# A change to a kernel

A Trainium2 kernel in Tile. Each change is traced through the code before it is run; then its result is given, and at the end why.

## The inputs

From the reference program:

~~~python
kernel_name = 'mk_adaln_ffn_d1_seqx_r2_033c92'
~~~

The reference program's inputs, by name, type and shape:

~~~text
x: float32 [32, 128, 2048]
condB_codebook: float32 [32]
L0_cond_weight: float32 [2048, 2048]
L0_cond_scale_log: float32 [2048, 16, 1]
L0_cond_lora_A: float32 [64, 2048]
L0_cond_lora_B: float32 [2048, 64]
L0_ffn_W_base: float32 [2048, 2048]
L0_ffn_b_base: float32 [2048]
L0_ffn_A_w: float32 [16, 2048]
L0_ffn_B_w: float32 [2048, 16]
L0_ffn_router_w: float32 [8, 2048]
L0_ffn_cores: float32 [8, 16, 16]
~~~

## The kernel

This version passes the check below. Parts that the changes do not touch are left out, as marked.

~~~python
from contextlib import ExitStack
from itertools import chain
import concourse.bass as bass
import concourse.tile as tile
from concourse import mybir
from concourse.bass import ts
from concourse.masks import make_identity
from concourse._compat import with_exitstack
F32 = mybir.dt.float32
BF16 = mybir.dt.bfloat16
U16 = mybir.dt.uint16
I32 = mybir.dt.int32
AF = mybir.ActivationFunctionType
ALU = mybir.AluOpType
AX = mybir.AxisListType
PSUM = bass.MemoryType.PSUM
DRAM = bass.MemoryType.DRAM
P = 128
BIG = 3.0e38
LORA_SCALE = 32.0 / 64.0
MIX_SCALE = 32.0 / 16.0
NL = 5
def quantizer_tables(nc, work, const, psum, cb, index, beside):
    K = cb.shape[1]
    levels = K.bit_length() - 1
    assert K == 1 << levels == 32
    v = nc.vector
    def new(name, n=K):
        return work.tile([P, n], F32, name=name)
# ... lines 30 to 32 left out
    before = new("before")
# ... lines 34 to 39 left out
    def leaves():
        for d in range(levels):
            n, k = 1 << d, K >> (d + 1)
            node = t[:, k - 1 : k + (n - 1) * 2 * k : 2 * k].unsqueeze(2).to_broadcast([P, n, k])
            low = lo.rearrange("p (n c) -> p n c", n=n)[:, :, k : 2 * k]
            high = hi.rearrange("p (n c) -> p n c", n=n)[:, :, 0:k]
            yield v.tensor_tensor(low, low, node, ALU.max)
            yield v.tensor_tensor(high, high, node, ALU.min)
    beside = chain(beside, leaves())
    top, rtop = new("top", 1), new("rtop", 1)
    v.tensor_reduce(top, cb, AX.X, ALU.max, apply_absolute_value=True)
    next(beside, None)
    v.tensor_scalar(top, top, 1e-8, None, ALU.max)
    next(beside, None)
    v.reciprocal(rtop, top)
    next(beside, None)
    v.tensor_scalar(cb, cb, rtop, None, ALU.mult)
    next(beside, None)
    v.tensor_tensor(t[:, 0 : K - 1], cb[:, 0 : K - 1], cb[:, 1:K], ALU.add)
    next(beside, None)
    v.tensor_scalar(t[:, 0 : K - 1], t[:, 0 : K - 1], 0.5, None, ALU.mult)
    next(beside, None)
    own = new("own")
    v.transpose(own, t)
    next(beside, None)
    own = own[:, 0:1]
    same, rank = new("same"), new("rank")
    v.scalar_tensor_tensor(same, t, own, before, ALU.is_equal, ALU.mult)
    next(beside, None)
    v.scalar_tensor_tensor(same, t, own, same, ALU.is_lt, ALU.add)
    next(beside, None)
    some = new("some", 1)
    def row(out, total):
        wide = new(f"wide_{out.name}")
        v.tensor_copy(wide, total.to_broadcast([P, K]))
        next(beside, None)
        v.transpose(out, wide)
        next(beside, None)
    v.tensor_reduce(some, same, AX.X, ALU.add)
    next(beside, None)
    row(rank, some)
    v.scalar_tensor_tensor(same, rank, column, t, ALU.is_equal, ALU.mult)
    next(beside, None)
    mine = new("mine", 1)
    v.tensor_reduce(mine, same, AX.X, ALU.add)
    next(beside, None)
    neg_t = const.tile([P, K], F32, name="neg_t")
    minus = new("minus", 1)
    v.tensor_scalar(minus, mine, -1.0, 0.0, ALU.mult, ALU.add)
    next(beside, None)
    row(neg_t, minus)
    for _ in beside:
        pass
    v.scalar_tensor_tensor(lo, lo, mine, cb, ALU.is_le, ALU.mult)
    next(beside, None)
    v.scalar_tensor_tensor(lo, hi, mine, lo, ALU.is_gt, ALU.mult)
    next(beside, None)
    value = new("value", 1)
    v.tensor_reduce(value, lo, AX.X, ALU.add)
    next(beside, None)
    step = psum.tile([P, K], F32, name="step")
    row(step, value)
    rise = const.tile([P, NL], F32, name="rise")
    past = const.tile([P, NL], F32, name="past")
    v.tensor_copy(rise[:, 1:NL], step[:, 0 : NL - 1])
    v.tensor_tensor(rise[:, 0:1], step[:, 0:1], cb[:, 0:1], ALU.subtract)
    v.tensor_tensor(rise[:, 1:NL], step[:, 1:NL], rise[:, 1:NL], ALU.subtract)
    v.tensor_scalar(past, neg_t[:, 0:NL], -1.0, None, ALU.mult)
    return neg_t, step, rise, past
def exp_exact(nc, v, work, out, x, n):
    shape = list(x.shape)
    k, r, y, spare = (work.tile(shape, F32, name=f"exp_{a}{n}") for a in ("k", "r", "y", "spare"))
    bits = work.tile(shape, I32, name=f"exp_bits{n}")
    half = 1.5 * 2.0**23
    def fused(out, in0, scalar, in1, op0, op1):
        if v is nc.vector:
            v.scalar_tensor_tensor(out, in0, scalar, in1, op0, op1)
        else:
            v.tensor_scalar(spare, in0, scalar, None, op0)
            v.tensor_tensor(out, spare, in1, op1)
    yield v.tensor_scalar(x, x, -87.0, 88.0, ALU.max, ALU.min)
    yield v.tensor_scalar(k, x, 1.44269504088896341, half, ALU.mult, ALU.add)
    yield v.tensor_scalar(k, k, half, None, ALU.subtract)
    yield fused(r, k, -0.693359375, x, ALU.mult, ALU.add)
    yield fused(r, k, 2.12194440e-4, r, ALU.mult, ALU.add)
    yield v.tensor_scalar(y, r, 1.9875691500e-4, None, ALU.mult)
    for c in (1.3981999507e-3, 8.3334519073e-3, 4.1665795894e-2, 1.6666665459e-1, 5.0000001201e-1):
        yield fused(y, y, c, r, ALU.add, ALU.mult)
    yield v.tensor_tensor(y, y, r, ALU.mult)
    yield v.tensor_tensor(y, y, r, ALU.add)
    yield v.tensor_scalar(bits, k, 127.0, float(1 << 23), ALU.add, ALU.mult)
    yield fused(out, y, 1.0, bits.bitcast(F32), ALU.add, ALU.mult)
@with_exitstack
def adaln_ffn_kernel(
# ... lines 134 to 142 left out
    wbT: bass.AP,
    bias: bass.AP,
    raT: bass.AP,
    bwT: bass.AP,
    cores: bass.AP,
    outT: bass.AP,
):
    nc = tc.nc
    D, N = xT.shape
    NS, _, NM, _ = weight.shape
    NB = wbT.shape[0]
    OQ = wbT.shape[3]
    O = NB * OQ
    BC = OQ // 4
    NOB = O // P
    NI = D // P
    R = lora_A.shape[0]
    NRA = raT.shape[2]
    Q = bwT.shape[0]
    E = NRA - Q
    K = codebook.shape[0]
    T = K - 1
    F = NM * P
    RP = 32
    TG = 1024
    HT = TG // 2
    QT = TG // 4
    NG = N // TG
    NSUB = TG // P
    OUTER = [1, 5, 6, 2, 3, 7, 4]
    INNER = [1, 6, 5, 2, 7, 3, 4]
    slot = {m: i for i, m in enumerate(OUTER)}
    place = {m: i for i, m in enumerate((1, 2, 4, 5, 6, 3, 7))}
    NK = NS // 4
    HB = NK * 2
    strip = [j * NK + k for k in range(NK) for j in range(4)]
    const = ctx.enter_context(tc.tile_pool(name="const", bufs=1))
    dram = ctx.enter_context(tc.tile_pool(name="dram", bufs=1, space=DRAM))
    rac = const.tile([P, NS, RP], F32, name="rac")
    cb = const.tile([P, K], F32, name="cb")
    ident = const.tile([P, P], F32, name="ident")
    ones = const.tile([P, 1], F32, name="ones")
    stack = const.tile([P, RP], F32, name="stack")
    accs = [const.tile([P, HT], F32, name=f"accs_{h}") for h in range(2)]
    cores_sb = const.tile([P, 4, RP], F32, name="cores_sb")
    bw_sb = const.tile([P, NOB // 4, P], F32, name="bw_sb")
    def constants():
        make_identity(nc, ident)
        nc.gpsimd.memset(cores_sb, 0.0)
        nc.gpsimd.tensor_copy(ones, ident[:, Q : Q + 1])
        nc.gpsimd.tensor_copy(stack, ident[:, 0:RP])
# ... lines 194 to 203 left out
    wc_dram = [
        [dram.tile([P, 4, 4, BC], F32, name=f"wc_dram{g}{b}") for b in range(NB)] for g in range(NK)
    ]
    s_dram = dram.tile([7, 7, P, NK, OQ], F32, name="s_dram")
    UP = {1: 0, 2: 1, 7: 2, 4: 3}
    MORE = {5: 0, 6: 1, 3: 2}
    PAIRS = [(1, 2), (7, 4), (5, 6), (3,)]
    cols = {}
    def columns(g, b, up, more):
        cols[g, b] = {
            "up": up.rearrange("p (j b a c) -> p j b a c", j=4, b=2, a=2),
            "more": more.rearrange("p (j b a c) -> p j b a c", j=3, b=2, a=2),
        }
    def fetch(g, b, js=range(4), q=nc.sync):
        for j in js:
            ih, col = j // 2, j % 2
            q.dma_start(
                cols[g, b]["up"][:, ih::2, col],
                wc_dram[g][b][:, j].rearrange("p (h a) c -> p h a c", a=2),
            )
    def outer_w(v, g, b):
        up, more = cols[g, b]["up"], cols[g, b]["more"]
        def t(out, in0, in1, op):
            out, in0, in1 = (x.rearrange("p b a c -> p (b a c)") for x in (out, in0, in1))
            v.tensor_tensor(out, in0, in1, op)
        t(more[:, 0], up[:, 2], up[:, 3], ALU.add)
        t(more[:, 1], more[:, 0], up[:, 0], ALU.subtract)
        t(up[:, 2], up[:, 0], up[:, 2], ALU.subtract)
        t(more[:, 2], up[:, 1], more[:, 1], ALU.subtract)
    def inner_w(v, z, w11, w21, w12, w22):
        v.tensor_tensor(z[:, :, 0], w21, w22, ALU.add)
        v.tensor_tensor(z[:, :, 1], z[:, :, 0], w11, ALU.subtract)
        v.tensor_tensor(z[:, :, 3], w11, w21, ALU.subtract)
        v.tensor_tensor(z[:, :, 2], w12, z[:, :, 1], ALU.subtract)
    def some(g, b, ms):
        which, at = ("up", UP) if ms[0] in UP else ("more", MORE)
        return cols[g, b][which][:, at[ms[0]] : at[ms[0]] + len(ms)]
    def inner_some(v, g, b, ms, z):
        z = z.rearrange("p (o m c) -> p o m c", m=4, c=BC)
        y = some(g, b, ms)
        inner_w(v, z[:, 0 : len(ms)], *(y[:, :, c, a] for c in range(2) for a in range(2)))
        cols[g, b][ms] = z
    def put(g, b, ms, q=nc.sync):
        c = ts(b, BC)
        y, z = some(g, b, ms), cols[g, b][ms]
        step = slot[ms[-1]] - slot[ms[0]] or 1
        to = s_dram[slot[ms[0]] : slot[ms[-1]] + 1 : step].rearrange("k m p g o -> p k m g o")
        for n in range(len(ms)):
            q.dma_start(to[:, n, 1:3, g, c], y[:, n, 1])
            q.dma_start(to[:, n, 3:7, g, c], z[:, n])
        q.dma_start(to[:, :, 0, g, c], y[:, :, 0, 0])
    def last_outer(b):
        outer_w(nc.vector, NK - 1, b)
    def last_inner(b, ms, z):
        inner_some(nc.vector, NK - 1, b, ms, z)
    def last_put(b, *sets):
        for ms in sets:
            put(NK - 1, b, ms, nc.gpsimd)
    with ExitStack() as sa:
        sa.enter_context(tc.manual_schedule())
        lap = sa.enter_context(tc.tile_pool(name="lap", bufs=4))
        cl = sa.enter_context(tc.tile_pool(name="cl", bufs=1))
        xsp = sa.enter_context(tc.tile_pool(name="xsp", bufs=2))
        spool = sa.enter_context(tc.tile_pool(name="spool", bufs=2))
        wcp = sa.enter_context(tc.tile_pool(name="wcp", bufs=3))
        big1 = sa.enter_context(tc.tile_pool(name="big1", bufs=1))
        apool = sa.enter_context(tc.tile_pool(name="apool", bufs=3))
        ca = sa.enter_context(tc.tile_pool(name="ca", bufs=1))
        wpool = sa.enter_context(tc.tile_pool(name="wpool", bufs=2))
        zp = sa.enter_context(tc.tile_pool(name="zp", bufs=2))
        psum_t = sa.enter_context(tc.tile_pool(name="psum_t", bufs=1, space=PSUM))
        psum_d = sa.enter_context(tc.tile_pool(name="psum_d", bufs=1, space=PSUM))
        psum_m = sa.enter_context(tc.tile_pool(name="psum_m", bufs=3, space=PSUM))
        psum_a = sa.enter_context(tc.tile_pool(name="psum_a", bufs=2, space=PSUM))
        acc = [psum_a.tile([P, HT], F32, tag="acc", name=f"acc_{h}") for h in range(2)]
        scale = ca.tile([P, NS, NM], F32, name="scale")
        rscale = ca.tile([P, NS, NM], F32, name="rscale")
        lora_BT_sb = ca.tile([2 * R, 2, 4, P], F32, name="lora_BT_sb")
        strips = {}
        def load_w(i, n=1):
            w = wpool.tile([P, NM, P], F32, tag="w", name=f"w_{i}")
            for h in range(n):
                m = ts(h, NM // n)
                nc.sync.dma_start(w[:, m], weight[strip[i]][:, m])
            strips.setdefault(i, {})["w"] = w
        def load_la(i, q=nc.sync):
            la = lap.tile([2 * R, P], F32, tag="la", name=f"la_{i}")
            for h in range(2):
                q.dma_start(la[h * R : h * R + R], lora_A[:, ts(strip[i], P)])
            strips.setdefault(i, {})["la"] = la
        def delta(i, f):
            d = psum_d.tile([P, NM // 2, P], F32, tag="d", name=f"d_{i}_{f}")
            for n in range(4):
                for h in range(2):
                    rows = slice(h * R, h * R + R)
                    nc.tensor.matmul(
                        d[:, 4 * h + n, :], lora_BT_sb[rows, f, n, :], strips[i]["la"][rows],
                        start=True, stop=True,
                    )
            strips[i]["d"] = d
        def half(i, f, t):
            return strips[i][t][:, ts(f, NM // 2), :]
        def new_a(i):
            strips[i]["a"] = apool.tile([P, NM, P], F32, tag="a", name=f"a_{i}")
        def lora_part(i, f):
            w = half(i, f, "w")
            nc.vector.scalar_tensor_tensor(w, strips[i]["d"], LORA_SCALE, w, ALU.mult, ALU.add)
        def rescaled(i, f, v=nc.vector):
            w = half(i, f, "w")
            r = rscale[:, strip[i], ts(f, NM // 2)]
            v.tensor_tensor(w, w, r.unsqueeze(2).to_broadcast([P, NM // 2, P]), ALU.mult)
        mpool = sa.enter_context(tc.tile_pool(name="mpool", bufs=2))
        mpool0 = sa.enter_context(tc.tile_pool(name="mpool0", bufs=1))
        with tc.tile_pool(name="tables", bufs=1) as tables:
            index = tables.tile([P, K], F32, name="index")
# ... lines 319 to 321 left out
            log = tables.tile([P, NS * NM], F32, name="log")
# ... lines 323 to 328 left out
            load_la(0, nc.scalar)
            load_w(0, 2)
            new_a(0)
            load_w(1)
            for i in range(1, 3):
                load_la(i)
            flat, rflat = (a.rearrange("p s m -> p (s m)") for a in (scale, rscale))
            first_scales = exp_exact(nc, nc.vector, tables, flat[:, 0:NM], log[:, 0:NM], 0)
            neg_t, step, rise, past = quantizer_tables(nc, tables, const, psum_t, cb, index, first_scales)
            nc.vector.reciprocal(rflat[:, 0:NM], flat[:, 0:NM])
            nc.scalar.copy(strips[0]["a"].rearrange("p m i -> p (m i)"), cb[:, 0:1].to_broadcast([P, F]))
            for _ in exp_exact(nc, nc.gpsimd, tables, flat[:, NM:], log[:, NM:], 1):
                pass
            for f in range(2):
# ... lines 343 to 345 left out
        ypool = sa.enter_context(tc.tile_pool(name="ypool", bufs=1))
        big0 = sa.enter_context(tc.tile_pool(name="big0", bufs=1))
        lora_B_sb = zp.tile([P, NM, R], F32, tag="z", name="lora_B_sb")
        nc.sync.dma_start(lora_B_sb, lora_B.rearrange("(m p) r -> p m r", p=P))
        NST = NB // 2
        wb = []
        for b in range(NST):
            t = (big0, big1)[b].tile([P, NM, OQ], F32, tag="wb", name=f"wb_{b}")
# ... lines 354 to 357 left out
        ra_sb = cl.tile([P, NM, RP], F32, name="ra_sb")
        nc.vector.memset(ra_sb, 0.0)
        nc.sync.dma_start(ra_sb[:, :, 0:NRA], raT)
        raw = cl.tile([P, P], F32, name="raw")
        NC = 4
        CM = NM // NC
        stream = [(b, c) for b in range(NST, NB) for c in range(NC)] * (NS + 1)
        pieces = []
        def load_piece(q=nc.sync):
            if len(pieces) < len(stream):
                b, c = stream[len(pieces)]
                t = wcp.tile([P, CM, OQ], F32, tag="wbp", name=f"wbp_{len(pieces)}")
                q.dma_start(t, wbT[b][:, ts(c, CM), :])
                pieces.append(t)
        for _ in range(3):
            load_piece()
        taken = iter(range(len(stream)))
        def scaled(i, f):
            if f == 0:
                new_a(i)
            nc.scalar.mul(half(i, f, "a"), strips[i]["d"], LORA_SCALE)
        def normalize(i, f):
            w = half(i, f, "w")
            nc.gpsimd.tensor_tensor(w, w, half(i, f, "a"), ALU.add)
            rescaled(i, f, nc.gpsimd)
        def first_step(i):
            return 2 if i == 0 else 5 if i < 6 else 4
        def scalar_level(i, f, r, part):
            q, a = half(i, f, "w"), half(i, f, "a")
            if part == 0:
                strips[i]["sg"] = mpool0.tile([P, NM // 2, P], BF16, tag="sg", name=f"sg_{i}_{f}{r}")
                nc.scalar.activation(strips[i]["sg"], q, AF.Relu, bias=neg_t[:, r : r + 1])
            sg = strips[i]["sg"]
            if part == 1:
                nc.scalar.activation(sg, sg, AF.Sign)
            if part == 2 and r == 0:
                nc.scalar.activation(a, sg, AF.Identity, bias=cb[:, 0:1], scale=rise[:, 0:1])
            elif part == 2:
                strips[i]["lx"] = mpool0.tile([P, NM // 2, P], F32, tag="lx", name=f"lx_{i}_{f}")
                nc.scalar.activation(strips[i]["lx"], sg, AF.Copy, scale=rise[:, r : r + 1])
        def level(v, lv, i, f, r):
            v.tensor_scalar(lv, half(i, f, "w"), past[:, r : r + 1], rise[:, r : r + 1], ALU.is_gt, ALU.mult)
        def pool_levels(i, f):
            a = half(i, f, "a")
            lv = mpool0.tile([P, NM // 2, P], F32, tag="lv", name=f"lv_{i}_{f}")
            for r in range(1, first_step(i) - 1):
                level(nc.gpsimd, lv, i, f, r)
                nc.gpsimd.tensor_tensor(a, a, lv, ALU.add)
        def vector_level(i, f):
            strips[i]["lx"] = mpool0.tile([P, NM // 2, P], F32, tag="lx", name=f"lx_{i}_{f}")
            level(nc.vector, strips[i]["lx"], i, f, first_step(i) - 1)
        def last_level(i, f):
            a = half(i, f, "a")
            nc.gpsimd.tensor_tensor(a, a, strips[i]["lx"], ALU.add)
        def new_mask(i, r):
            return mpool.tile([P, F], BF16, tag="above", name=f"above_{i}_{r}")
        def raise_to(i, r, above, f, n):
            c = ts(f, F // n)
            q = strips[i]["w"].rearrange("p m i -> p (m i)")[:, c]
            a = strips[i]["a"].rearrange("p m i -> p (m i)")[:, c]
            nc.scalar.activation(above[:, c], q, AF.Relu, bias=neg_t[:, r : r + 1])
            nc.vector.copy_predicated(
                a, above[:, c].bitcast(U16), step[:, r : r + 1].to_broadcast([P, F // n])
            )
        def quantize(i, at):
            for r in range(first_step(i), T):
                raise_to(i, r, new_mask(i, r), 0, 1)
                for do in at.pop(r - first_step(i), []):
                    do()
            assert not at
        def straight_through(i):
            last = i == NS - 1
            n = 4 if last else 2
            for h in range(n):
                m = ts(h, NM // n)
                w, a = strips[i]["w"][:, m, :], strips[i]["a"][:, m, :]
                sc = scale[:, strip[i], m].unsqueeze(2).to_broadcast([P, NM // n, P])
                v = nc.vector if last else nc.gpsimd
                v.tensor_tensor(a, a, w, ALU.subtract)
                v.tensor_tensor(a, a, w, ALU.add)
                v.tensor_tensor(a, a, sc, ALU.mult)
        lora_c = cl.tile([2 * R, NB // 2, OQ], F32, name="lora_c")
        lora_r = cl.tile([R, RP], F32, name="lora_r")
        def lora_columns(pair):
            ps = psum_m.tile([P, OQ], F32, tag="m", name=f"lc_{pair}")
            for c in range(NC):
                t = [wb[pair][:, ts(c, CM), :], pieces[next(taken)]]
                for m in range(CM):
                    for h in range(2):
                        nc.tensor.matmul(
                            ps[h * R : h * R + R],
                            lora_B_sb[:, CM * c + m, :],
                            t[h][:, m, :],
                            start=c == 0 and m == 0,
                            stop=c == NC - 1 and m == CM - 1,
                            tile_position=(0, h * R),
                            skip_group_check=True,
# ... lines 455 to 457 left out
        def lora_router():
            ps = psum_m.tile([P, OQ], F32, tag="m", name="lc_r")
            for m in range(NM):
                nc.tensor.matmul(
                    ps[:R, :RP], lora_B_sb[:, m, :], ra_sb[:, m, :], start=(m == 0), stop=(m == NM - 1)
                )
            nc.scalar.mul(lora_r, ps[:R, :RP], LORA_SCALE)
        def low_rank(i, bs):
            for b in bs:
                rows = slice(b // NST * R, b // NST * R + R)
                nc.tensor.matmul(
                    strips[i][b], strips[i]["la"][rows], lora_c[rows, b % NST, :],
                    start=False, stop=True,
                )
        def multiply(i, b, c):
            if c == 0:
                strips[i][b] = psum_m.tile([P, OQ], F32, tag="m", name=f"m_{i}_{b}")
            ps = strips[i][b]
            t = wb[b][:, ts(c, CM), :] if b < NST else pieces[next(taken)]
            for m in range(CM):
                nc.tensor.matmul(
                    ps, strips[i]["a"][:, CM * c + m, :], t[:, m, :], start=c == 0 and m == 0, stop=False
                )
            if c == 0 and b == strip[i] % 4:
                nc.tensor.matmul(ps[:, ts(strip[i] // 4, BC)], ident, ident, start=False, stop=False)
            if b >= NST:
                load_piece(nc.scalar if i == NS - 1 else nc.sync)
        def multiply_router(i):
            ps = psum_m.tile([P, OQ], F32, tag="m", name=f"m_{i}_r")
            for m in range(NM):
                j = m % 4
                nc.tensor.matmul(
                    ps[RP * j : RP * j + RP, 0:P], ra_sb[:, m, :], strips[i]["a"][:, m, :],
                    start=m < 4, stop=m >= NM - 4 and j > 0, tile_position=(0, RP * j),
                    skip_group_check=True,
                )
            nc.tensor.matmul(
                ps[0:RP, 0:P], lora_r, strips[i]["la"][:R], start=False, stop=True,
                tile_position=(0, 0), skip_group_check=True,
            )
            strips[i]["r"] = ps
        def router_parts(i):
            nc.scalar.copy(raw, strips[i]["r"][:, 0:P])
        def router_sum(i):
            nc.tensor.matmul(strips[i]["r"][:, P : P + RP], raw, stack, start=True, stop=True)
        def keep(i, b):
            out = spool.tile([P, 4, BC], F32, tag="out", name=f"out_{i}_{b}")
            nc.scalar.copy(out.rearrange("p q c -> p (q c)"), strips[i][b])
            (nc.scalar if i == NS - 1 else nc.sync).dma_start(wc_dram[i // 4][b][:, i % 4], out)
        def keep_router(i):
            nc.scalar.copy(rac[:, strip[i], :], strips[i]["r"][:, P : P + RP])
        def load_route(i, h):
            for n in range(2):
                if i == NS - 1 and h == 1:
                    x = mpool.tile([P, F], BF16, tag="above", name=f"xs_{i}_{h}{n}").bitcast(F32)
                else:
                    x = xsp.tile([P, 2 * HT], F32, tag="xs", name=f"xs_{i}_{h}{n}")
                nc.sync.dma_start(x, xT[ts(strip[i], P), ts(2 * h + n, 2 * HT)])
                strips[i]["x", 2 * h + n] = x
        def route(i, h):
            for j in range(4):
                nc.tensor.matmul(
                    acc[h][RP * j : RP * j + RP],
                    rac[:, strip[i], :],
                    strips[i]["x", 2 * h + j // 2][:, ts(j % 2, HT)],
                    start=i == 0,
                    stop=i == NS - 1,
                    tile_position=(0, RP * j),
                    skip_group_check=True,
                )
        first = {}
        def first_fetch(h):
            g = NK - 1
            t = ypool.tile([P, 2048], F32, tag="up", name=f"first_{h}")
            z = ypool.tile([P, 1536], F32, tag="more", name=f"first_z_{h}")
            first[h] = (
                t[:, 0:1024].rearrange("p (b a k c) -> p b a k c", b=2, a=2, k=2),
                z[:, 0:1024].rearrange("p (o m c) -> p o m c", o=1, m=4),
            )
            for col in range(2):
                for k in range(2):
                    nc.gpsimd.dma_start(first[h][0][:, col, :, k], wc_dram[g][2 * h + k][:, col, 0:2])
        def first_make(h):
            y, z = first[h]
            y = y.rearrange("p b a k c -> p b a (k c)")
            inner_w(nc.gpsimd, z, *(y[:, c : c + 1, a] for c in range(2) for a in range(2)))
        def first_put(h):
            y, z = first[h]
            y = y.rearrange("p b a k c -> p b a (k c)")
            c = ts(h, 2 * BC)
            to = s_dram[slot[1]].rearrange("m p g o -> p m g o")
            nc.gpsimd.dma_start(to[:, 0, NK - 1, c], y[:, 0, 0])
            nc.gpsimd.dma_start(to[:, 1:3, NK - 1, c], y[:, 1])
            nc.gpsimd.dma_start(to[:, 3:7, NK - 1, c], z[:, 0])
        def late_columns():
            t = big0.tile([P, NM, OQ], F32, tag="wb", name="late").rearrange("p m o -> p (m o)")
# ... lines 554 to 559 left out
            for b in (0, 2):
                if b == 0:
                    z = ypool.tile([P, 2048], F32, tag="up", name="late_z0")
                    z = (z[:, 0:1024], z[:, 1024:2048], t[:, 7168:8192])
                else:
                    more = ypool.tile([P, 1536], F32, tag="more", name="late_z1")
                    z = ypool.tile([P, 2048], F32, tag="up", name="late_z2")
# ... lines 567 to 570 left out
                last_inner(b, (3,), z[2][:, 0:512])
                last_inner(b, (4,), z[2][:, 512:1024])
                last_put(b, (5, 6), (2, 7), (3,), (4,))
        LV = ((9, 11, 12), (13, 15, 16), (17, 19, 21))
        made = {5: [(0, 0)], 6: [(0, 1)], 7: [(0, 2)], 8: [(0, 3)], 9: [(1, 0)], 10: [(1, 1)],
                11: [(1, 2)], 12: [(1, 3)], 13: [(2, 0)], 14: [(2, 1)], 15: [(2, 2), (2, 3)]}
        def products(i, bs, c):
            for b in bs:
                multiply(i, b, c)
            if c == NC - 1:
                low_rank(i, bs)
        masks = [new_mask(0, r) for r in range(2)]
        for f in range(2):
            for r in range(2):
                raise_to(0, r, masks[r], f, 2)
        constants()
        for i in range(NS):
            at = {}
            def behind(r, f, *args):
                at.setdefault(r, []).append(lambda: f(*args))
            if i > 1:
                products(i - 2, (3, 1), NC - 1)
                route(i - 2, 0)
                behind(0, load_route, i - 2, 1)
                behind(5, keep, i - 2, 3)
                behind(6, keep, i - 2, 1)
            if i + 1 < NS:
                delta(i + 1, 0)
                if i > 0:
                    behind(3, load_w, i + 1)
                behind(7, scaled, i + 1, 0)
                behind(8, normalize, i + 1, 0)
                for r, f, parts in ((0, 0, LV[0]), (first_step(i + 1) - 1, 0, LV[1]), (0, 1, LV[2])):
                    for n, p in enumerate(parts):
                        behind(p, scalar_level, i + 1, f, r, n)
                behind(10, scaled, i + 1, 1)
                behind(11, normalize, i + 1, 1)
                behind(13, pool_levels, i + 1, 0)
                behind(19, last_level, i + 1, 0)
                behind(20, pool_levels, i + 1, 1)
                behind(22, vector_level, i + 1, 1)
                behind(23, last_level, i + 1, 1)
            if i > 0:
                behind(9, load_route, i - 1, 0)
                for c in range(2):
                    behind(2 + 3 * c, products, i - 1, (2, 0), c)
                if i + 1 < NS:
                    behind(7, delta, i + 1, 1)
                if i > 1:
                    behind(8, route, i - 2, 1)
                for c in range(2, NC):
                    behind(2 + 3 * c, products, i - 1, (2, 0), c)
                behind(13, multiply_router, i - 1)
                behind(14, keep, i - 1, 2)
                behind(15, keep, i - 1, 0)
                for c in range(NC - 1):
                    behind((16, 19, 21)[c], products, i - 1, (3, 1), c)
                behind(17, router_sum, i - 1)
                behind(22, keep_router, i - 1)
                behind(16, router_parts, i - 1)
                if i + 2 < NS:
                    behind(20, load_la, i + 2)
            else:
                behind(4, nc.vector.reciprocal, rflat[:, NM:], flat[:, NM:])
                behind(7, delta, i + 1, 1)
                behind(22, lora_columns, 0)
                behind(23, lora_columns, 1)
                behind(24, lora_router)
            for n, (g, b) in enumerate(made.get(i, [])):
                step_of = (4, 9, 12, 13, 17, 24, 25) if len(made[i]) == 1 else (
                    (4, 6, 8, 9, 10, 12, 13) if n == 0 else (17, 19, 21, 22, 23, 25, 26)
                )
                def begin(g, b):
                    columns(
                        g, b,
                        ypool.tile([P, 2048], F32, tag="up", name=f"up_{g}_{b}"),
                        ypool.tile([P, 1536], F32, tag="more", name=f"more_{g}_{b}"),
                    )
                    fetch(g, b)
                def inner_pair(g, b, ms):
                    z = zp.tile([P, 1024], F32, tag="z", name=f"z_{g}_{b}_{ms[0]}")
                    inner_some(nc.gpsimd, g, b, ms, z)
                behind((0, 14)[n], begin, g, b)
                r = step_of
                behind(r[0], outer_w, nc.gpsimd, g, b)
                behind(r[1], inner_pair, g, b, PAIRS[0])
                behind(r[1], inner_pair, g, b, PAIRS[1])
# ... lines 658 to 662 left out
                behind(r[6], put, g, b, PAIRS[3])
            quantize(i, at)
            straight_through(i)
        last = NS - 1
        products(last - 1, (3, 1), NC - 1)
        route(last - 1, 0)
        load_route(last - 1, 1)
        keep(last - 1, 3)
        keep(last - 1, 1)
        for h in range(2):
            first_fetch(h)
            first_make(h)
            first_put(h)
        for bs in ((2, 0), (3, 1)):
            for c in range(NC):
                products(last, bs, c)
                if bs[0] == 2 and c == 1:
                    route(last - 1, 1)
                    for h in range(2):
                        load_route(last, h)
            if bs[0] == 2:
                multiply_router(last)
                router_parts(last)
            for b in bs:
                keep(last, b)
            if bs[0] == 2:
                router_sum(last)
                keep_router(last)
                late_columns()
        for h in range(2):
            route(last, h)
        for h in range(2):
            nc.scalar.copy(accs[h], acc[h])
    ctx.enter_context(tc.manual_schedule())
    def pool(name, bufs=1, **kwargs):
        return ctx.enter_context(tc.tile_pool(name=name, bufs=bufs, reuse_waits="tile", **kwargs))
# ... lines 699 to 715 left out
    def load_x(tag, g, ih, th):
        x = (xpA if tag == "xA" else xp).tile([P, HB, HT], F32, tag=tag, name=f"{tag}_{g}_{ih}{th}")
        for h in range(2):
            c = ts(h, HB // 2)
            nc.sync.dma_start(x[:, c], xTr[:, ts(2 * ih + h, HB // 2), ts(2 * g + th, HT)])
        live[tag] = x
    def load_s(n):
        k, m = OUTER[n // 7 % 7], INNER[n % 7]
        s = stp.tile([P, NK, OQ], F32, tag="s", name=f"s_{n}")
        nc.sync.dma_start(s, s_dram[slot[k], place[m]])
        state["s", n] = s
    def blk(x, a, b):
        return x[:, a * NK : (a + 1) * NK, b * QT : (b + 1) * QT]
    def outer(out, in0, in1, piece):
        c = ts(piece, HB // 4)
        nc.vector.tensor_tensor(live[out][:, c], live[in0][:, c], live[in1][:, c], ALU.subtract)
    OPERAND = {1: "xA", 5: "xB", 6: "xC", 2: "xA", 3: "xB", 7: "xA", 4: "xC"}
    def inner(n, t):
        x = live[OPERAND[OUTER[n % 7]]]
        out = tp.tile([P, NK, QT], F32, tag=f"t{t}", name=f"t{t}_{n}")
        state["t", n, t] = out
        in0, in1 = {
            1: lambda: (blk(x, 0, 1), blk(x, 0, 0)),
            2: lambda: (blk(x, 1, 1), state["t", n, 1]),
            3: lambda: (blk(x, 1, 1), blk(x, 0, 1)),
            4: lambda: (state["t", n, 2], blk(x, 1, 0)),
        }[t]()
        nc.vector.tensor_tensor(out, in0, in1, ALU.subtract)
    KEY = {1: "a", 2: "a", 6: "b", 5: "c", 3: "c", 7: "d", 4: "e"}
    PER = HT // QT
    def new_z(n):
        o, m = n // 7, INNER[n % 7]
        state["z", o, KEY[m]] = ps_z.tile([P, NK, QT], F32, tag="z", name=f"z_{n}")
    def product(n):
        o, m = n // 7, INNER[n % 7]
        x = live[OPERAND[OUTER[o % 7]]]
        rhs = {1: (0, 0), 2: (1, 0), 3: (1, 1)}.get(m)
        rhs = blk(x, *rhs) if rhs else state["t", o, {4: 4, 5: 1, 6: 2, 7: 3}[m]]
        s = state["s", n]
        mixed = OUTER[o % 7] in MIXED
        more = m in (2, 3) or mixed and m in (7, 4)
        if not more:
            new_z(n)
        z = state["z", o, KEY[m]]
        for c in range(NK):
            for k in range(NK):
                nc.tensor.matmul(
                    z[:, c, :],
                    s[:, k, ts(c, P)],
                    rhs[:, k, :],
                    start=not more and k == 0 and c % PER == 0,
                    stop=k == NK - 1 and c % PER == PER - 1 and not (mixed and m in (2, 3)),
                    skip_group_check=True,
# ... lines 769 to 771 left out
    MIXED = {2: (0, 0), 3: (0, 1), 7: (1, 1), 4: (1, 2)}
    def mixture(n):
# ... lines 774 to 778 left out
        for turn in range(2):
            for i in range(4):
# ... lines 781 to 790 left out
                )
    def bufs(g):
        return {t: state.get((t, g)) for t in ("M1", "M5", "U2", "C12")}
    def new(t, g):
        state[t, g] = home[t].tile([P, HB, HT], F32, tag=t, name=f"{t}_{g}")
        return state[t, g]
    def temp(t, o):
        state[t, o] = up.tile([P, NK, QT], F32, tag=t, name=f"{t}_{o}")
        return state[t, o]
    def block(g, o, a, b, ps, how):
        kind = OUTER[o % 7]
        add = ALU.subtract if kind == 4 else ALU.add
# ... lines 803 to 815 left out
        else:
            c = cp.tile([P, NK, QT], F32, tag="c", name=f"c_{o}_{a}{b}")
            how(c)
            nc.gpsimd.tensor_tensor(dst, dst, c, add)
    def after(n):
# ... lines 821 to 851 left out
        elif m == 4:
# ... lines 853 to 855 left out
            )
    def join(t, g, parts):
        u = state["U2", g]
        m5 = state["M5", g]
        out = new("C12", g) if t == "C12" else m5
        for a in range(2):
            for b in range(2):
                nc.gpsimd.tensor_tensor(blk(out, a, b), blk(u, a, b), blk(m5, a, b), ALU.add)
    def logits(g):
        ps = ps_z.tile([P, 2 * NK, P], F32, tag="z", name=f"ra_{g}")
        for n in range(4):
            nc.tensor.matmul(ps[:, n], accs[g // 2][:, ts(n, P)], ident, start=True, stop=True)
        state["ra", g] = ps
    def softmax(g):
        ra = rp.tile([P, NSUB, NRA], F32, tag="ra", name=f"ra_sb_{g}")
# ... lines 871 to 874 left out
        stat = rp.tile([P, NSUB], F32, tag="stat", name=f"stat_{g}")
        nc.vector.tensor_reduce(stat, lg, AX.X, ALU.max)
        e = rp.tile([P, NSUB, E], F32, tag="e", name=f"e_{g}")
        nc.vector.tensor_tensor(e, lg, stat.unsqueeze(2).to_broadcast([P, NSUB, E]), ALU.subtract)
        nc.scalar.activation(e, e, AF.Exp)
        total = rp.tile([P, NSUB], F32, tag="total", name=f"total_{g}")
# ... lines 881 to 883 left out
        z = rp.tile([P, NSUB, E, Q], F32, tag="zt", name=f"zt_{g}")
# ... lines 885 to 892 left out
    def flip(g):
        z = state["zt", g]
        ps = ps_z.tile([P, NSUB, P], F32, tag="z", name=f"zt_ps_{g}")
        for j in range(NSUB):
            nc.tensor.transpose(ps[:, j], z[:, j, :], ident)
        nc.scalar.copy(z, ps)
    def mix(g):
        mx = rp.tile([P, 3, 3, QT], F32, tag="mx", name=f"mx_{g}")
        ps = ps_z.tile([P, 2, HT], F32, tag="z", name=f"mx_ps_{g}")
# ... lines 902 to 913 left out
    def store(t, g, ph, th, a, b):
        c = HB * ph + NK * a
        to = outr[:, c : c + NK, (2 * g + th) * HT + b * QT : (2 * g + th) * HT + (b + 1) * QT]
        nc.sync.dma_start(to, blk(state[t, g], a, b))
    def store_half(t, g, ph, th, a):
        c = HB * ph + NK * a
        nc.sync.dma_start(outr[:, c : c + NK, ts(2 * g + th, HT)], state[t, g][:, ts(a, NK)])
    def store_last(t, g, ph, th):
        c = HB * ph + NK
        for h in range(2):
            to = outr[:, c + 2 * h : c + 2 * h + 2, (2 * g + th) * HT : (2 * g + th) * HT + QT]
            nc.sync.dma_start(to, blk(state[t, g], 1, 0)[:, 2 * h : 2 * h + 2])
    early, late, last = {}, {}, {}
    def at(where, n, f, *args):
        where.setdefault(n, []).append((f, args))
    at(early, 4, lambda g: load_x("xC", g, 1, 1))
# ... lines 930 to 950 left out
    def last_fetch(b, t, q):
        buf = home[t].tile([P, 4096], F32, tag=t, name=f"last_{b}")
        columns(NK - 1, b, buf[:, 0:2048], buf[:, 2048:3584])
        fetch(NK - 1, b, q=q)
    NP = 49
# ... lines 956 to 963 left out
    zs = home["M5"].tile([P, 4096], F32, tag="M5", name="last_z")
    zs = [zs[:, ts(h, 1024)] for h in range(4)]
    zs += [cp.tile([P, 1024], F32, tag="c", name=f"last_z{h}") for h in range(2)]
# ... lines 967 to 970 left out
    for n, b in enumerate((1, 3)):
# ... lines 972 to 974 left out
        last_put(b, (2, 7), (3,), (4,))
    def do(where, n):
        for g in range(NG):
            for f, args in where.get(n - NP * g, []):
                f(g, *args)
# ... lines 980 to 1002 left out
):
    import numpy as np
    a = {k: np.asarray(v) for k, v in locals().items() if k != "np"}
    O, D = a["L0_cond_weight"].shape
# ... lines 1007 to 1022 left out
def kernel(**inputs):
# ... lines 1024 to 1029 left out
    for name, v in _layouts(**inputs).items():
        v = np.ascontiguousarray(v)
        arrays[f"in_{name}"] = v
        args.append(
            nc.dram_tensor(f"in_{name}", v.shape, mybir.dt.from_np(v.dtype), kind="ExternalInput").ap()
        )
    n, d = shape[0] * shape[1], shape[2]
    args.append(nc.dram_tensor("outT", (d, n), F32, kind="ExternalOutput").ap())
# ... lines 1038 to 1042 left out
~~~

## The check

Each version is built for the chip and then run in the instruction-level simulator with its race detector on. The run must end, and the outputs must be finite and agree with the reference within bounds. A version can fail by a data race, a semaphore race, a deadlock, NaN or inf, wrong values, a read of memory that it has not written, or a refusal by the build. The simulator fills memory that was never written with NaN and refuses most reads of bytes that still belong to an earlier tile. Tile gives a tile its slot at its first write; tiles of one tag take their slots in the order in which the code first writes them, while other ready work may be reordered; a deadlock over slots is found when the kernel is built.

## Change 1, to the kernel above

~~~diff
--- before.py
+++ after.py
@@ -8,7 +8,8 @@
 from concourse._compat import with_exitstack
 F32 = mybir.dt.float32
 BF16 = mybir.dt.bfloat16
-U16 = mybir.dt.uint16
+F8 = mybir.dt.float8e5
+U8 = mybir.dt.uint8
 I32 = mybir.dt.int32
 AF = mybir.ActivationFunctionType
 ALU = mybir.AluOpType
@@ -17,9 +18,10 @@
 DRAM = bass.MemoryType.DRAM
 P = 128
 BIG = 3.0e38
+GAIN = 2.0**126
 LORA_SCALE = 32.0 / 64.0
 MIX_SCALE = 32.0 / 16.0
-NL = 5
+NL = 4
 def quantizer_tables(nc, work, const, psum, cb, index, beside):
     K = cb.shape[1]
     levels = K.bit_length() - 1
@@ -85,7 +87,9 @@
     next(beside, None)
     neg_t = const.tile([P, K], F32, name="neg_t")
     minus = new("minus", 1)
-    v.tensor_scalar(minus, mine, -1.0, 0.0, ALU.mult, ALU.add)
+    v.tensor_scalar(minus, mine, 2.0, -GAIN, ALU.min, ALU.mult)
+    next(beside, None)
+    v.tensor_scalar(minus, minus, 0.0, None, ALU.add)
     next(beside, None)
     row(neg_t, minus)
     for _ in beside:
@@ -104,7 +108,7 @@
     v.tensor_copy(rise[:, 1:NL], step[:, 0 : NL - 1])
     v.tensor_tensor(rise[:, 0:1], step[:, 0:1], cb[:, 0:1], ALU.subtract)
     v.tensor_tensor(rise[:, 1:NL], step[:, 1:NL], rise[:, 1:NL], ALU.subtract)
-    v.tensor_scalar(past, neg_t[:, 0:NL], -1.0, None, ALU.mult)
+    v.tensor_scalar(past, neg_t[:, 0:NL], -1.0 / GAIN, None, ALU.mult)
     return neg_t, step, rise, past
 def exp_exact(nc, v, work, out, x, n):
     shape = list(x.shape)
@@ -312,7 +316,7 @@
             w = half(i, f, "w")
             r = rscale[:, strip[i], ts(f, NM // 2)]
             v.tensor_tensor(w, w, r.unsqueeze(2).to_broadcast([P, NM // 2, P]), ALU.mult)
-        mpool = sa.enter_context(tc.tile_pool(name="mpool", bufs=2))
+        mpool = sa.enter_context(tc.tile_pool(name="mpool", bufs=4))
         mpool0 = sa.enter_context(tc.tile_pool(name="mpool0", bufs=1))
         with tc.tile_pool(name="tables", bufs=1) as tables:
             index = tables.tile([P, K], F32, name="index")
@@ -380,13 +384,11 @@
             w = half(i, f, "w")
             nc.gpsimd.tensor_tensor(w, w, half(i, f, "a"), ALU.add)
             rescaled(i, f, nc.gpsimd)
-        def first_step(i):
-            return 2 if i == 0 else 5 if i < 6 else 4
         def scalar_level(i, f, r, part):
             q, a = half(i, f, "w"), half(i, f, "a")
             if part == 0:
                 strips[i]["sg"] = mpool0.tile([P, NM // 2, P], BF16, tag="sg", name=f"sg_{i}_{f}{r}")
-                nc.scalar.activation(strips[i]["sg"], q, AF.Relu, bias=neg_t[:, r : r + 1])
+                nc.scalar.activation(strips[i]["sg"], q, AF.Relu, bias=neg_t[:, r : r + 1], scale=GAIN)
             sg = strips[i]["sg"]
             if part == 1:
                 nc.scalar.activation(sg, sg, AF.Sign)
@@ -395,36 +397,36 @@
             elif part == 2:
                 strips[i]["lx"] = mpool0.tile([P, NM // 2, P], F32, tag="lx", name=f"lx_{i}_{f}")
                 nc.scalar.activation(strips[i]["lx"], sg, AF.Copy, scale=rise[:, r : r + 1])
-        def level(v, lv, i, f, r):
-            v.tensor_scalar(lv, half(i, f, "w"), past[:, r : r + 1], rise[:, r : r + 1], ALU.is_gt, ALU.mult)
+        def half_step(i):
+            return i - 1 in made
         def pool_levels(i, f):
             a = half(i, f, "a")
             lv = mpool0.tile([P, NM // 2, P], F32, tag="lv", name=f"lv_{i}_{f}")
-            for r in range(1, first_step(i) - 1):
-                level(nc.gpsimd, lv, i, f, r)
-                nc.gpsimd.tensor_tensor(a, a, lv, ALU.add)
-        def vector_level(i, f):
-            strips[i]["lx"] = mpool0.tile([P, NM // 2, P], F32, tag="lx", name=f"lx_{i}_{f}")
-            level(nc.vector, strips[i]["lx"], i, f, first_step(i) - 1)
+            v = nc.gpsimd
+            for r in range(1, NL - 1 if f == 0 or half_step(i) else NL):
+                v.tensor_scalar(lv, half(i, f, "w"), past[:, r : r + 1], rise[:, r : r + 1], ALU.is_gt, ALU.mult)
+                v.tensor_tensor(a, a, lv, ALU.add)
         def last_level(i, f):
             a = half(i, f, "a")
             nc.gpsimd.tensor_tensor(a, a, strips[i]["lx"], ALU.add)
         def new_mask(i, r):
-            return mpool.tile([P, F], BF16, tag="above", name=f"above_{i}_{r}")
+            return mpool.tile([P, F], F8, tag="above", name=f"above_{i}_{r}")
         def raise_to(i, r, above, f, n):
             c = ts(f, F // n)
             q = strips[i]["w"].rearrange("p m i -> p (m i)")[:, c]
             a = strips[i]["a"].rearrange("p m i -> p (m i)")[:, c]
-            nc.scalar.activation(above[:, c], q, AF.Relu, bias=neg_t[:, r : r + 1])
+            nc.scalar.activation(above[:, c], q, AF.Relu, bias=neg_t[:, r : r + 1], scale=GAIN, saturate=False)
             nc.vector.copy_predicated(
-                a, above[:, c].bitcast(U16), step[:, r : r + 1].to_broadcast([P, F // n])
+                a, above[:, c].bitcast(U8), step[:, r : r + 1].to_broadcast([P, F // n])
             )
         def quantize(i, at):
-            for r in range(first_step(i), T):
+            if half_step(i):
+                raise_to(i, NL - 1, new_mask(i, NL - 1), 1, 2)
+            for r in range(NL if i else 2, T):
                 raise_to(i, r, new_mask(i, r), 0, 1)
-                for do in at.pop(r - first_step(i), []):
+                for do in at.pop(r - NL, []):
                     do()
-            assert not at
+            assert not at, at
         def straight_through(i):
             last = i == NS - 1
             n = 4 if last else 2
@@ -508,8 +510,8 @@
             nc.scalar.copy(rac[:, strip[i], :], strips[i]["r"][:, P : P + RP])
         def load_route(i, h):
             for n in range(2):
-                if i == NS - 1 and h == 1:
-                    x = mpool.tile([P, F], BF16, tag="above", name=f"xs_{i}_{h}{n}").bitcast(F32)
+                if i >= NS - 2 and h == 1:
+                    x = mpool0.tile([P, 2 * HT], F32, tag=("lv", "lx")[n], name=f"xs_{i}_{h}{n}")
                 else:
                     x = xsp.tile([P, 2 * HT], F32, tag="xs", name=f"xs_{i}_{h}{n}")
                 nc.sync.dma_start(x, xT[ts(strip[i], P), ts(2 * h + n, 2 * HT)])
@@ -571,7 +573,6 @@
                 last_inner(b, (3,), z[2][:, 0:512])
                 last_inner(b, (4,), z[2][:, 512:1024])
                 last_put(b, (5, 6), (2, 7), (3,), (4,))
-        LV = ((9, 11, 12), (13, 15, 16), (17, 19, 21))
         made = {5: [(0, 0)], 6: [(0, 1)], 7: [(0, 2)], 8: [(0, 3)], 9: [(1, 0)], 10: [(1, 1)],
                 11: [(1, 2)], 12: [(1, 3)], 13: [(2, 0)], 14: [(2, 1)], 15: [(2, 2), (2, 3)]}
         def products(i, bs, c):
@@ -592,26 +593,26 @@
                 products(i - 2, (3, 1), NC - 1)
                 route(i - 2, 0)
                 behind(0, load_route, i - 2, 1)
-                behind(5, keep, i - 2, 3)
-                behind(6, keep, i - 2, 1)
+                behind(2, keep, i - 2, 3)
+                behind(3, keep, i - 2, 1)
             if i + 1 < NS:
                 delta(i + 1, 0)
                 if i > 0:
-                    behind(3, load_w, i + 1)
-                behind(7, scaled, i + 1, 0)
-                behind(8, normalize, i + 1, 0)
-                for r, f, parts in ((0, 0, LV[0]), (first_step(i + 1) - 1, 0, LV[1]), (0, 1, LV[2])):
+                    behind(1, load_w, i + 1, 2)
+                behind(4, scaled, i + 1, 0)
+                behind(4, normalize, i + 1, 0)
+                behind(10, scaled, i + 1, 1)
+                behind(10, normalize, i + 1, 1)
+                for r, f, parts in ((0, 0, (11, 12, 13)), (NL - 1, 0, (14, 15, 18)), (0, 1, (19, 20, 21))):
                     for n, p in enumerate(parts):
                         behind(p, scalar_level, i + 1, f, r, n)
-                behind(10, scaled, i + 1, 1)
-                behind(11, normalize, i + 1, 1)
-                behind(13, pool_levels, i + 1, 0)
+                behind(14, pool_levels, i + 1, 0)
                 behind(19, last_level, i + 1, 0)
-                behind(20, pool_levels, i + 1, 1)
-                behind(22, vector_level, i + 1, 1)
-                behind(23, last_level, i + 1, 1)
+                behind(21, pool_levels, i + 1, 1)
             if i > 0:
                 behind(9, load_route, i - 1, 0)
+                if i == NS - 1:
+                    behind(9, load_route, i - 1, 1)
                 for c in range(2):
                     behind(2 + 3 * c, products, i - 1, (2, 0), c)
                 if i + 1 < NS:
@@ -621,24 +622,24 @@
                 for c in range(2, NC):
                     behind(2 + 3 * c, products, i - 1, (2, 0), c)
                 behind(13, multiply_router, i - 1)
-                behind(14, keep, i - 1, 2)
-                behind(15, keep, i - 1, 0)
+                behind(16, keep, i - 1, 2)
+                behind(17, keep, i - 1, 0)
                 for c in range(NC - 1):
-                    behind((16, 19, 21)[c], products, i - 1, (3, 1), c)
-                behind(17, router_sum, i - 1)
-                behind(22, keep_router, i - 1)
-                behind(16, router_parts, i - 1)
+                    behind((17, 20, 22)[c], products, i - 1, (3, 1), c)
+                behind(19, router_sum, i - 1)
+                behind(23, keep_router, i - 1)
+                behind(18, router_parts, i - 1)
                 if i + 2 < NS:
                     behind(20, load_la, i + 2)
             else:
                 behind(4, nc.vector.reciprocal, rflat[:, NM:], flat[:, NM:])
                 behind(7, delta, i + 1, 1)
                 behind(22, lora_columns, 0)
-                behind(23, lora_columns, 1)
-                behind(24, lora_router)
+                behind(24, lora_columns, 1)
+                behind(25, lora_router)
             for n, (g, b) in enumerate(made.get(i, [])):
-                step_of = (4, 9, 12, 13, 17, 24, 25) if len(made[i]) == 1 else (
-                    (4, 6, 8, 9, 10, 12, 13) if n == 0 else (17, 19, 21, 22, 23, 25, 26)
+                step_of = (3, 5, 10, 13, 17, 23, 25) if len(made[i]) == 1 else (
+                    (4, 6, 8, 9, 10, 12, 13) if n == 0 else (17, 19, 21, 22, 23, 24, 25)
                 )
                 def begin(g, b):
                     columns(
@@ -665,10 +666,12 @@
             straight_through(i)
         last = NS - 1
         products(last - 1, (3, 1), NC - 1)
-        route(last - 1, 0)
-        load_route(last - 1, 1)
+        for h in range(2):
+            route(last - 1, h)
         keep(last - 1, 3)
         keep(last - 1, 1)
+        for h in range(2):
+            load_route(last, h)
         for h in range(2):
             first_fetch(h)
             first_make(h)
@@ -676,10 +679,6 @@
         for bs in ((2, 0), (3, 1)):
             for c in range(NC):
                 products(last, bs, c)
-                if bs[0] == 2 and c == 1:
-                    route(last - 1, 1)
-                    for h in range(2):
-                        load_route(last, h)
             if bs[0] == 2:
                 multiply_router(last)
                 router_parts(last)
~~~

### Trace

1. The hunks in order.
- Names: `U16` goes; `F8`, `U8` and `GAIN = 2.0**126` come; `NL` goes from 5 to 4, so `rise` and `past` become [P, 4].
- `quantizer_tables`: `minus` becomes min(mine, 2) times -GAIN, plus 0.0; `past` is scaled back by -1/GAIN.
- `mpool`: 2 buffers become 4, and masks go from BF16 to F8.
- `scalar_level` and `raise_to`: `scale=GAIN`; `raise_to` also gets `saturate=False` and a U8 bitcast.
- `first_step`, `level`, `vector_level` go; `half_step` comes; `pool_levels` and `quantize` change their ranges.
- `load_route`: strips 14 and 15 with h=1 use the `mpool0` tags "lv" and "lx".
- The loop: keys of `keep`, `load_w`, `scaled`, `normalize`, the level calls, the router calls, `lora_columns`, `lora_router` and `step_of` move.
- The tail: `route(last - 1, 1)` and `load_route(last, h)` move ahead of `first_fetch`.

2. Sizes. `made` names g up to 2, and group NK-1 is handled separately after it, consistent with NK=4 and NS=16. `late` views [P, NM, OQ] with columns up to 8192, consistent with NM=16, OQ=512 and F=2048. Masks take 4 x 2048 = 8192 bytes against 2 x 4096 before, so there is no growth.

3. Does the scaled mask still mean q > threshold? `minus` is -GAIN*min(mine, 2). The tables divide the codebook by its largest magnitude, so real thresholds are midpoints within [-1, 1]. Multiplying by 2^126 is exact there. A positive difference of even 2^-30 becomes 2^96, which overflows F8 to infinity under `saturate=False`; that byte is nonzero and is used only as a U8 predicate. A negative one becomes 0 by Relu. `past` multiplies by -2^-126, a normal power of two, which restores the threshold. The bias reaches -2^127, which is finite. Whether the builder accepts `saturate` or an F8 infinity as a mask is not settled by the printed lines; nothing there contradicts it.

4. Are all levels covered? For i=0, `a` starts from `cb[:, 0:1]`, the two masks before the loop do r=0 and 1, and `quantize` starts at 2. For i=1, the first half takes 0 on ScalarE, 1 and 2 on GpSimd, and 3 through `lx`. The second half takes 0, then `range(1, 4)`. For i=6, `half_step` is true because 5 is in `made`: the second half gets 0, 1, 2 from the levels and 3 from `raise_to(i, NL - 1, ..., 1, 2)`. For i=15, 14 is in `made`, so the same. All then go on from 4. Coverage is complete.

5. Does every key get popped? T=31, so r-NL runs 0..26 for i>0 and -2..26 for i=0. The largest printed key is 25. `assert not at, at` holds for the printed keys; the few hidden `behind` lines use `step_of`.

6. PSUM tag "m" has three slots. At key 2, `keep(i-2, 3)` is appended before the products, so `m_{i-1}_2` takes the free slot and `m_{i-1}_0` takes that of `m_{i-2}_3`. `keep(i-2, 1)` at 3 frees one for the router at 13. The products (3, 1) at 17 come after keeps at 16 and 17, the latter appended first. The router order is 13, 18, 19, 23. No slot wait points forward here.

7. `psum_d` has one slot. `scaled(i+1, 0)` at 4 reads `d_{i+1}_0` before `delta(i+1, 1)` at 7 replaces it; `scaled(i+1, 1)` at 10 follows. Closed by those keys.

8. "lv" and "lx" as route buffers. In i=15, `load_route(14, 1)` at 9 comes when no level calls are queued, since i+1 < NS is false. The last users are `pool_levels(15, 1)` at 21 and `last_level(15, 0)` at 19 of i=14. `route(14, 1)` in the tail precedes `load_route(15, 1)`, and `keep_router(14)` at key 23 precedes both routes. Each x tile is [P, 1024] F32, as the level tiles are. These lifetimes do not overlap.

9. `load_w(i+1, 2)` at key 1: the slot belonged to `w_{i-1}`, whose last reader is `straight_through(i-1)`, before iteration i. For i=0 no load is queued, as `load_w(1)` ran earlier. Both halves are written before `normalize` at 4.

10. Now the inputs of the moved `normalize`. It calls `rescaled(i, f, nc.gpsimd)`, which reads `rscale[:, strip[i], ts(f, NM // 2)]`. For i=0 the target strip is 1. Who has written its reciprocals by then? `strip` runs k outer and j inner, so strip[1] = 1*4 + 0 = 4, flat columns 64..71 for f=0.

11. The printed writers of `rflat` are two. Before the loop, `nc.vector.reciprocal(rflat[:, 0:NM], flat[:, 0:NM])` writes only columns 0..15. The rest come from `behind(4, nc.vector.reciprocal, rflat[:, NM:], flat[:, NM:])` in the else branch for i=0.

12. Which runs first? Both now have key 4. `behind` appends, and `for do in at.pop(r - NL, [])` runs in list order. In i=0 the block `if i + 1 < NS` appends `scaled(1, 0)` and `normalize(1, 0)` first; the `else` branch appends the reciprocal afterwards. So at r=8 the GpSimd multiply over columns 64..71 is written before VectorE writes them. Before the change, key 8 against 4 put the reciprocal first.

13. Could something turn the order round? Tile derives dependencies from access history in code order: the read comes first, so the reciprocal becomes a write after a read and must wait for it. The section is also under `tc.manual_schedule()`. The read therefore finds bytes never written; `rscale` is a single-buffer constant tile with no prior printed writer there. The hidden lines around the tables could in theory fill it, but the explicit reciprocal of exactly `NM:` is the place that does so in the printed code.

14. The consequence. GpSimd multiplies `w_1` by unwritten, NaN-filled memory. There is no race, because Tile orders the two accesses, and no cycle. Only strip 1's first half suffers: `normalize(1, 1)` is at 10.

15. Weighing. The early read in i=0 happens on every schedule and is met before any output. The F8 infinities and the `saturate` argument are a lesser uncertainty. The forecast is a failure by a read of `rscale` before it is written, with NaN as the later symptom.

Verdict before the run: it reads memory that it has not written, or goes out of bounds (chance of passing: 4 in 100).

### Result

The version read memory that it had not written, or went out of bounds.

~~~text
RuntimeError: Attempt to read data for sbuf tensor rscale_133 (id: 16) accessed memory that's uninitialized
~~~

## Trying a fix

Steps 10 to 14 found this fault: the message's `rscale_133` is the `rscale` tile, whose columns 64 to 71 `normalize(1, 0)` reads at key 4, ahead of the reciprocal queued under the same key. The repair must queue that writer earlier; key 2 restores its old place, r=6.

~~~diff
--- before.py
+++ after.py
@@ -633,5 +633,5 @@
                     behind(20, load_la, i + 2)
             else:
-                behind(4, nc.vector.reciprocal, rflat[:, NM:], flat[:, NM:])
+                behind(2, nc.vector.reciprocal, rflat[:, NM:], flat[:, NM:])
                 behind(7, delta, i + 1, 1)
                 behind(22, lora_columns, 0)
~~~

For i=0 key 2 is reached at r=6, before `normalize(1, 0)` at r=8, and `exp_exact` has written `flat[:, NM:]` before the loop. Later strips read columns already filled. No tile, slot or byte is added. The remaining risk is a second fault behind the early stop: F8 infinities used as masks, the `lv` and `lx` route buffers, or the moved `step_of` keys with their left-out lines. None shows a printed conflict, so a pass is likely. Chance of passing: 87 in 100.

The patched version passed the check.

The pass confirms that the write now precedes the read and cures the fault in the simulator; the patched version was not run on a chip. Key 2 at r=6 is the trip that held the reciprocal before change 1, so no order is added beyond the old one and no part of the change is given up. The pass also bears out the forecast's reading that no second fault hid behind the stop. The try's "must" was too strict: a later key for `normalize(1, 0)`, or appending the reciprocal first under key 4, would also put the write before the read.

## Why change 1 failed

Order in the code decides: a dependency comes from the accesses already traced, so a read emitted before its only printed writer cannot wait for it. The rule comes from the code and Tile's access tracking. Before the change, keys 4 and 8 put the write at r = 6 and the read at r = 10.

The result on a chip would be wrong too (not run): the multiply would be ordered before the reciprocal, scaling half of strip 1 by whatever SBUF held.

The trace in hindsight. Step 12 decided it, and it holds: the two calls share a key, and the append order within it puts the read first. Step 13 left open whether hidden lines around the tables fill `rscale`; the message settles that bytes read were unwritten. Step 3 left open whether the builder accepts `saturate` and F8 infinities as masks; the patched version differs by one line and passes the check, so that doubt closes for the build and the simulator only. Step 5 rested partly on hidden `behind` lines, whose keys the pass bears out through `assert not at, at`, and step 2 inferred its sizes.

To carry over. When calls are moved between keys of a deferred-call table, check each call against the writer of its input: the write needs an earlier key, or, where the two share a key, an earlier place in the append order of that key.
